# A change to a kernel

A Trainium2 kernel in raw Bass. Each change is traced through the code before it is run; then its result is given, and at the end why.

## The inputs

From the reference program:

~~~python
kernel_name = 'mk_gps_d2_gnn_r8_7fe35a'
~~~

The reference program's inputs, by name, type and shape:

~~~text
x: float32 [6250, 256]
src: int32 [100000]
dst: int32 [100000]
L0_gnn_w11: float32 [256, 256]
L0_gnn_b11: float32 [256]
L0_gnn_w12: float32 [256, 256]
L0_gnn_b12: float32 [256]
L0_gnn_w21: float32 [256, 256]
L0_gnn_b21: float32 [256]
L0_gnn_w22: float32 [256, 256]
L0_gnn_b22: float32 [256]
L0_mix_wq: float32 [256, 256]
L0_mix_wk: float32 [256, 256]
L0_mix_wv: float32 [256, 256]
L0_mix_wo: float32 [256, 256]
L0_mix_bo: float32 [256]
L0_mix_ln_k_g: float32 [64]
L0_mix_ln_k_b: float32 [64]
L0_mix_ln_v_g: float32 [64]
L0_mix_ln_v_b: float32 [64]
L0_ffn_weight: float32 [256, 256]
L0_ffn_bias: float32 [256]
L1_gnn_W: float32 [256, 64]
L1_gnn_Wl: float32 [4, 64]
L1_gnn_Wr: float32 [4, 64]
L1_gnn_b: float32 [64]
L1_mix_w_norm1: float32 [256]
L1_mix_w_qkv: float32 [256, 768]
L1_mix_w_out: float32 [256, 256]
L1_mix_b_out: float32 [256]
L1_mix_w_norm2: float32 [256]
L1_ffn_gamma: float32 [256]
L1_ffn_beta: float32 [256]
L1_ffn_Wr: float32 [256, 8]
L1_ffn_br: float32 [8]
L1_ffn_W1: float32 [8, 256, 512]
L1_ffn_b1: float32 [8, 512]
L1_ffn_W2: float32 [8, 512, 256]
L1_ffn_b2: float32 [8, 256]
~~~

## The kernel

This version passes the check below. Parts that the changes do not touch are left out, as marked.

~~~python
from contextlib import ExitStack
import concourse.bass as bass
from concourse import mybir
P = 128
N, D = 6250, 256
E = 100000
EDGE_ROOM = (E + 2 * P - 1) // P * P
TILES = (N + P - 1) // P
TAIL = N - (TILES - 1) * P
NPAD = TILES * P
LANES = 125
COLS = E // LANES
CH = 10
# ... lines 14 to 26 left out
SC = (SLOT_TILES + P - 1) // P
AW = 260
GW = 68
EXPERTS, HID = 8, 512
EX_TILES = ((2 * N + EXPERTS * (P - 1)) // P + 1) // 2 * 2
RING = 8
# ... lines 33 to 48 left out
    def sb(self, name, shape, dt=F32):
        return self.ctx.enter_context(self.nc.sbuf_tensor(f"{self.name}_{name}", shape, dt))
    def ps(self, name, shape=(P, 512), dt=F32):
        return self.ctx.enter_context(self.nc.psum_tensor(f"{self.name}_{name}", list(shape), dt))
    def sem(self, name):
        self.taken.append(self.nc.alloc_semaphore(f"{self.name}_{name}"))
        return self.taken[-1]
# ... lines 56 to 110 left out
def row_to_all(ap, parts=P):
    return ap.partition_broadcast(parts)
def stage_load(nc, m):
    with Stage(nc, "load") as st:
# ... lines 115 to 130 left out
        def _(sp):
# ... lines 132 to 160 left out
            sp.dma_start(m.X[0:TAIL, (TILES - 1) * D:TILES * D], m.x[whole:N, :]).then_inc(x_in, 16)
# ... lines 162 to 170 left out
        def _(pool):
            nc.gpsimd.memset(m.next_i[:, :], NOWHERE).then_inc(next_set, 1)
            nc.gpsimd.memset(m.X[:, (TILES - 1) * D:TILES * D], 0.0).then_inc(x_clear, 1)
# ... lines 174 to 240 left out
def stage_stats(nc, m, name, eps, with_rms=False):
    with Stage(nc, name) as st:
        parts = st.sb("parts", [P, TILES, 6])
        a, b = st.sb("a", [P, TILES]), st.sb("b", [P, TILES])
        var_done, root_done = st.sem("var_done"), st.sem("root_done")
        block = st.block()
        @block.vector
        def _(v):
# ... lines 249 to 265 left out
            v.drain().then_inc(var_done, 1)
            v.wait_ge(root_done, 1)
            nc.vector.reciprocal(m.rstd[:, :], m.rms_out[:, :])
            if with_rms:
# ... lines 270 to 275 left out
                v.drain().then_inc(var_done, 1)
                v.wait_ge(root_done, 2)
                nc.vector.reciprocal(b[:, :], m.rms_out[:, :])
                v.drain()
                nc.vector.tensor_tensor(m.rms_in[:, :], b[:, :], m.rstd[:, :], ALU.mult)
        @block.scalar
        def _(act):
            act.wait_ge(var_done, 1)
            nc.scalar.activation(m.rms_out[:, :], a[:, :], ACT.Sqrt).then_inc(root_done, 1)
            if with_rms:
                act.wait_ge(var_done, 2)
                nc.scalar.activation(m.rms_out[:, :], a[:, :], ACT.Sqrt).then_inc(root_done, 1)
class KeyValueSums:
    W2 = P + 1
    WIDE = 2 * (P + 1) + 2
    def __init__(self, nc, m, st):
        self.nc, self.m = nc, m
        self.xt, self.kn, self.vn = st.sb("kv_xt", [P, D]), st.sb("kv_kn", [P, D]), st.sb("kv_vn", [P, 2, P + 1])
        self.sq, self.mu = st.sb("kv_sq", [P, 2 * D]), st.sb("kv_mu", [P, 16])
        self.s2, self.va, self.rt = (st.sb(f"kv_{n}", [P, 8]) for n in ("s2", "va", "rt"))
# ... lines 296 to 301 left out
    def dve_begin(self, v):
# ... lines 303 to 309 left out
        nc.vector.tensor_tensor(w, w, self.mu[:, :].unsqueeze(2).broadcast_to([P, 16, 64]), ALU.subtract)
        v.drain().then_inc(self.centred, 1)
    def sp_load(self, sp, i):
        if i >= 1:
            sp.wait_ge(self.projected, i)
        sp.dma_start(self.xt[:, :], self.m.xnT[i * P:(i + 1) * P, :]).then_inc(self.xt_in, 16)
# ... lines 316 to 319 left out
    def pe_project(self, pe, i):
# ... lines 321 to 323 left out
        for c in range(2):
            mm = self.nc.tensor.matmul(self.pkv[:, :], self.xt[:, c * P:c * P + P], self.m.wkvT[:, c, :], start=(c == 0),
# ... lines 326 to 332 left out
    def dve_variance(self, v, i):
# ... lines 334 to 339 left out
        nc.vector.tensor_scalar(self.va[:, :], self.s2[:, :], 1.0 / 64, 1e-5, ALU.mult, ALU.add).then_inc(self.root_in, 1)
    def act_root(self, act, i):
# ... lines 342 to 344 left out
        self.nc.scalar.activation(self.rt[:, :], self.va[:, :], ACT.Sqrt).then_inc(self.rooted, 1)
    def dve_norm(self, v, i):
# ... lines 347 to 350 left out
        nc.vector.reciprocal(self.s2[:, :], self.rt[:, :])
# ... lines 352 to 354 left out
        for c in range(2):
            last = nc.vector.tensor_tensor(self.groups(self.vn[:, c, 0:P]), self.groups(self.pkv[:, D + c * P:D + c * P + P]),
                                           r[:, 4 + 2 * c:6 + 2 * c, :], ALU.mult)
        last.then_inc(self.kn_made, 1)
# ... lines 359 to 374 left out
class MixMatrix:
# ... lines 376 to 394 left out
    def pe_rows(self, pe):
        pe.wait_ge(self.spread_made, 1)
        for c in range(2):
            mm = self.nc.tensor.matmul(self.pv[:, c * P:c * P + P], self.spread[:, c * P:c * P + P], self.m.ident[:, :], start=True, stop=True)
# ... lines 399 to 423 left out
    def act_keep(self, act):
        act.wait_ge(self.u_done, 1)
        for c in range(2):
            self.nc.scalar.copy(self.u[c][:, :], self.pu[:, c * D:c * D + D])
# ... lines 428 to 435 left out
    def act_matrix(self, act):
        act.wait_ge(self.m_done, 1)
        for k in range(2):
            self.nc.scalar.copy(self.m.mixM[:, k, :], self.pu[:, k * D:k * D + D])
# ... lines 440 to 448 left out
def bins_of_histogram(nc, v, t, hist, base):
# ... lines 450 to 458 left out
    nc.vector.tensor_tensor(start[:, :], ends[:, :], tot[:, :], ALU.subtract)
# ... lines 460 to 462 left out
    for j in range(CH):
# ... lines 464 to 484 left out
class OrderedBins:
# ... lines 486 to 494 left out
    def pe_order(self, pe):
        nc, m = self.nc, self.m
        pe.wait_ge(self.keyed_made, 1)
        for k, t in enumerate((self.keyed, self.tiles)):
            tr = nc.tensor.transpose(self.ps[0:TILES, k * P:k * P + P], t[:, :], m.ident[:, :])
# ... lines 500 to 509 left out
    def dve_tables(self, v, t, off_i, bin_f, bin_i, bin_out):
# ... lines 511 to 525 left out
        nc.vector.tensor_tensor(self.first[:, :], self.ps[:, TILES:2 * TILES], self.tiles[:, :], ALU.subtract)
# ... lines 527 to 539 left out
        nc.vector.tensor_tensor(self.inside[:, :, :], self.inside[:, :, :], cmp[:, :, :], ALU.subtract)
# ... lines 541 to 545 left out
        nc.vector.tensor_copy(bin_i[:, :], bin_f[:, :]).then_inc(bin_out, 1)
# ... lines 547 to 554 left out
def slot_tables(nc, m, v, t, off_i, end, bin_f, bin_i, bin_out, left, step):
# ... lines 556 to 558 left out
    if step == 0:
# ... lines 560 to 564 left out
        nc.vector.tensor_tensor(below[:, :], a[:, :], below[:, :], ALU.subtract)
# ... lines 566 to 568 left out
    elif step == 1:
# ... lines 570 to 576 left out
        nc.vector.tensor_copy(bin_i[:, :], off[:, :]).then_inc(bin_out, 1)
# ... lines 578 to 590 left out
def one_hot_of_chunk(nc, m, to, c, key):
    bins = m.iota_row[0:LANES, 0:TILES].unsqueeze(1).broadcast_to([LANES, CH, TILES])
    k = cols(key, c * CH, CH).unsqueeze(2).broadcast_to([LANES, CH, TILES])
    return nc.vector.tensor_tensor(to[:, :, :], k, bins, ALU.is_equal)
class Ranking:
    def __init__(self, nc, m, st, key, base, run):
        self.nc, self.m, self.key, self.base, self.run = nc, m, key, base, run
        self.oh = [st.sb(f"rank_oh{s}", [LANES, CH, TILES], BF16) for s in range(2)]
        self.at = st.sb("at", [LANES, CH, TILES])
        self.oh_made, self.before, self.counted, self.after = (
            st.sem(s) for s in ("oh_made", "before", "counted", "after"))
# ... lines 602 to 628 left out
    def dve_rank(self, v, c, s):
# ... lines 630 to 632 left out
        self.nc.vector.tensor_reduce(cols(self.key, c * CH, CH), self.at[:, :, :], X_AXIS, ALU.add)
        v.drain()
class Scatter:
# ... lines 636 to 639 left out
    def columns(self, pool, first, count):
# ... lines 641 to 649 left out
                pool.indirect_dma_start(self.m.edges[self.which].rearrange("(e a) -> e a", a=1),
                                        bass.IndirectOffsetOnAxis(ap=self.idx[:, s, k:k + 1], axis=0),
                                        self.pay[:, s, k:k + 1], None).then_inc(self.sent[s], 16)
        in_twos(pool, count // 8, batch)
        for s in range(2):
# ... lines 655 to 661 stand in the diff
        bin_i = st.sb("bin_i", [P, SC], I32)
        oh = [st.sb(f"oh{k}", [LANES, CH, TILES], BF16) for k in range(RING3)]
        tables = (*(st.sb(n, [P, TILES]) for n in ("tot", "a", "b", "start", "below")), st.sb("ti", [P, TILES], I32),
                  st.sb("off", [P, SC]), st.sb("cmp", [P, SC, TILES]))
        raw, part = (st.sb(n, [P, SC, P], I32) for n in ("raw", "part"))
        loc, nbr = (st.sb(n, [P, SC, P]) for n in ("loc", "nbr"))
        key_i = part[:, :, :].rearrange("p c n -> p (c n)")[0:LANES, 0:COLS]
        down = nbr[:, :, :].rearrange("p c n -> p (c n)")[0:LANES, 0:COLS - 1]
# ... lines 670 to 676 stand in the diff
        ranking, scatter = Ranking(nc, m, st, key, base, tr[0]), Scatter(nc, m, st, 0, rank_i)
        ordered = OrderedBins(nc, m, st)
        (hot_made, hot_used, hist_done, wrong_made, wrong_sum, known, ranked, off_made, slots_ready, slots_turned, var_done,
         root_done, xn_made, xn_turned, rx_made, xt_made) = (st.sem(n) for n in (
             "hot_made", "hot_used", "hist_done", "wrong_made", "wrong_sum", "known", "ranked", "off_made", "slots_ready",
             "slots_turned", "var_done", "root_done", "xn_made", "xn_turned", "rx_made", "xt_made"))
        as_is, bin_out, bin_stored, bin_in, sorted_in = (st.sem(n) for n in ("as_is", "bin_out", "bin_stored", "bin_in", "sorted_in"))
        out_rx, out_xt = st.sems("out_rx"), st.sems("out_xt")
# ... lines 685 to 688 left out
        def _(v):
            nc.vector.tensor_scalar(key_i, m.packed[:, :], BITS + 7, None, ALU.logical_shift_right)
            v.drain()
            nc.vector.tensor_copy(m.key[:, :], key_i)
            v.drain()
            nc.vector.tensor_scalar(key_i, m.packed[:, :], NOWHERE, 7, ALU.bitwise_and, ALU.logical_shift_right)
# ... lines 695 to 700 stand in the diff
                one_hot_of_chunk(nc, m, oh[c % RING3], c, key).then_inc(hot_made, 1)
            nc.vector.tensor_scalar(m.next_i[:, :], m.next_i[:, :], 7, None, ALU.logical_shift_right)
            nc.vector.tensor_tensor(down, key[:, 0:COLS - 1], key[:, 1:COLS], ALU.is_gt)
            v.drain()
            nc.vector.tensor_copy(wrong[:, 0:1], m.next_i[:, :])
            nc.vector.tensor_reduce(wrong[:, 1:2], down, X_AXIS, ALU.add)
            v.drain()
            nc.vector.tensor_tensor(wrong[:, 2:3], key[:, COLS - 1:COLS], wrong[:, 0:1], ALU.is_gt)
# ... lines 709 to 713 left out
            ordered.dve_tables(v, tables, off_i, bin_f, bin_i, bin_out)
            nc.vector.tensor_scalar(va[0:1, 0:1], hist[0:1, CT:CT + 1], 1.0, None, ALU.min)
            v.drain()
            nc.vector.tensor_copy(m.unsorted[:, :], va[0:1, 0:1])
            v.drain().then_inc(known, 1)
            v.wait_ge(known, 1)
            with v.If(v.value_load(m.unsorted[0:1, 0:1], min_val=0, max_val=1) != 0):
                ranking.dve_one_hot(v, t_v, 0, 0)
                def chunk(c, s):
                    ranking.dve_read(v, t_v, c)
                    ranking.dve_rank(v, c, s)
                    if not (isinstance(c, int) and c == CHUNKS - 1):
# ... lines 726 to 728 left out
                with v.Fori(1, CHUNKS // 2 - 1) as q:
                    chunk(q * 2, 0)
                    chunk(q * 2 + 1, 1)
                chunk(CHUNKS - 2, 0)
                chunk(CHUNKS - 1, 1)
# ... lines 734 to 754 stand in the diff
            v.drain()
            nc.vector.tensor_copy(loc[:, :, :], part[:, :, :])
            v.drain()
            nc.vector.tensor_scalar(part[:, :, :], raw[:, :, :], BITS, None, ALU.logical_shift_right)
            for c in range(SC):
                nc.vector.tensor_scalar(loc[:, c, :], loc[:, c, :], bin_f2[:, c:c + 1], None, ALU.add)
# ... lines 761 to 778 stand in the diff
                nc.vector.tensor_copy(t[:, 512:SC * P], tr[2 * k + 1][:, 0:SC * P - 512])
        @block.gpsimd
        def _(pool):
            pool.wait_ge(as_is, 16)
            pool.wait_ge(known, 1)
            with pool.If(pool.value_load(m.unsorted[0:1, 0:1], min_val=0, max_val=1) != 0):
                pool.wait_ge(ranked, 1)
                scatter.columns(pool, 0, COLS)
            pool.wait_ge(off_made, 1)
            for k in range(SC):
                pool.indirect_dma_start(raw[:, k, :], None, m.edges[0].rearrange("(r c) -> r c", c=P),
                                        bass.IndirectOffsetOnAxis(ap=off_i[:, k:k + 1], axis=1)).then_inc(sorted_in, 16)
        @block.tensor
        def _(pe):
# ... lines 793 to 806 stand in the diff
                ranking.pe_begin(pe, t_t)
                def chunk(c, s):
                    ranking.pe_rest(pe, t_t, c, s)
                    if not (isinstance(c, int) and c == CHUNKS - 1):
                        ranking.pe_lanes_above(pe, t_t, c + 1, 1 - s)
                chunk(0, 0)
                chunk(1, 1)
                with pe.Fori(1, CHUNKS // 2 - 1) as q:
                    chunk(q * 2, 0)
                    chunk(q * 2 + 1, 1)
                chunk(CHUNKS - 2, 0)
# ... lines 818 to 848 stand in the diff
            sp.wait_ge(as_is, 16)
            sp.wait_ge(bin_out, 1)
            sp.dma_start(m.bin_dram[0].rearrange("(c p) -> p c", p=P), bin_i[:, :], allow_slow_non_contiguous=True).then_inc(bin_stored, 16)
            sp.wait_ge(bin_stored, 16)
            sp.dma_start(m.bin_row[:, :], m.bin_dram[0].rearrange("(a c) -> a c", a=1)).then_inc(bin_in, 16)
            for i in range(TILES):
                sp.wait_ge(rx_made, i + 1)
                sp.dma_start(m.relu_xn_table[i * P:(i + 1) * P, :], rx[:, i % 2, :]).then_inc(out_rx[i % 2], 16)
                sp.wait_ge(xt_made, i + 1)
                sp.dma_start(m.xnT[i * P:(i + 1) * P, :], xt[:, i % 2, :]).then_inc(out_xt[i % 2], 16)
            for k in range(2):
                sp.wait_ge(out_rx[k], 16 * ((TILES + 1 - k) // 2))
                sp.wait_ge(out_xt[k], 16 * ((TILES + 1 - k) // 2))
            sp.wait_ge(bin_in, 16)
def stage_slots(nc, m):
    with Stage(nc, "slots") as st:
        raw = st.sb("raw", [P, SC, P], I32)
        part = st.sb("part", [P, SC, P], I32)
        loc, nbr, past = st.sb("loc", [P, SC, P]), st.sb("nbr", [P, SC, P]), st.sb("past", [P, SC, P])
        pt = [st.ps(f"pt{k}") for k in range(4)]
        sorted_in, slots_ready, turned, bin_in = (st.sem(s) for s in ("sorted_in", "slots_ready", "turned", "bin_in"))
# ... lines 870 to 877 left out
        def _(sp):
            sp.dma_start(m.bin_row[:, :], m.bin_dram[1].rearrange("(a c) -> a c", a=1)).then_inc(bin_in, 16)
            sp.wait_ge(bin_in, 16)
        @block.vector
        def _(v):
# ... lines 883 to 895 left out
            for k, t in enumerate((m.LOC, m.GI)):
                nc.vector.tensor_copy(t[:, 0:512], pt[2 * k][:, :])
                nc.vector.tensor_copy(t[:, 512:SC * P], pt[2 * k + 1][:, 0:SC * P - 512])
        @block.tensor
        def _(pe):
            pe.wait_ge(slots_ready, 1)
            for k, t in enumerate((loc, nbr)):
                for c in range(SC):
                    nc.tensor.transpose(pt[2 * k + c // 4][:, (c % 4) * P:(c % 4 + 1) * P], t[:, c, :], m.ident[:, :])
            pe.drain().then_inc(turned, 1)
class GroupRanks:
    def __init__(self, nc, m, st, bank):
        self.nc, self.m = nc, m
        self.ge, self.rows = st.sb("ge", [LANES, GC, TILES], BF16), st.sb("rows", [LANES, TILES + 1])
        self.scratch = st.sb("picked", [LANES, COLS])
# ... lines 911 to 944 left out
    def dve_pick(self, v, g):
# ... lines 946 to 948 left out
        nc.vector.tensor_tensor(self.step[:, 1:TILES], q[:, 1:TILES], q[:, 0:TILES - 1], ALU.subtract)
# ... lines 950 to 1058 left out
class RunTables:
    def __init__(self, nc, m, st, sums, turns):
# ... lines 1061 to 1076 left out
        self.bin_f, self.bin_i = st.sb("bin_f", [P, SC]), st.sb("bin_i", [P, SC], I32)
        self.sums, self.turns = sums, turns
        (self.q_in, self.cleared, self.here_made, self.summed, self.at_made, self.turned, self.bin_out,
         self.bin_stored) = (st.sem(n) for n in ("q_in", "cleared", "here_made", "here_summed", "at_made", "turned_at",
# ... lines 1081 to 1085 left out
    def sp_end(self, sp):
        sp.wait_ge(self.bin_out, 1)
        sp.dma_start(self.m.bin_dram[1].rearrange("(c p) -> p c", p=P), self.bin_i[:, :],
                     allow_slow_non_contiguous=True).then_inc(self.bin_stored, 16)
        sp.wait_ge(self.bin_stored, 16)
# ... lines 1091 to 1096 left out
    def pe_turn(self, pe):
        pe.wait_ge(self.at_made, 1)
        for k in range(2):
            tr = self.nc.tensor.transpose(self.turns[0:RUNS, k * GROUPS:(k + 1) * GROUPS], self.at[k],
                                          self.m.ident[0:GROUPS, 0:GROUPS])
# ... lines 1102 to 1104 left out
    def dve_step(self, v, i):
# ... lines 1106 to 1109 left out
        if i == 0:
            v.wait_ge(self.q_in, 16)
            nc.vector.tensor_tensor(self.here[:, :], self.upto[:, 0:TILES], self.upto[:, 1:TILES + 1],
                                    ALU.subtract).then_inc(self.here_made, 1)
# ... lines 1114 to 1132 left out
        elif i == 3:
            prefix(nc, v, a, b)
            nc.vector.tensor_tensor(start[:, :], a[:, :], below[:, :], ALU.subtract)
        elif i == 4:
            nc.vector.tensor_tensor(self.to[:, :], self.to[:, :], start[0:GROUPS, :], ALU.add)
            nc.vector.tensor_tensor(self.by[:, :], self.ends[:, :], self.runs[:, :], ALU.subtract)
# ... lines 1139 to 1142 left out
        elif i in (5, 6, 7, 8):
            slot_tables(nc, m, v, self.tables, m.off_i, SRC_END, self.bin_f, self.bin_i, self.bin_out, m.left, i - 5)
        elif 9 <= i < 17:
# ... lines 1146 to 1148 left out
            for k, t in enumerate((self.frm, self.to)):
                nc.vector.tensor_tensor(self.by[:, 0:TILES - 1], t[:, 1:TILES], t[:, 0:TILES - 1], ALU.subtract)
# ... lines 1151 to 1189 left out
class Rounds:
# ... lines 1191 to 1210 left out
    def act_one_hots(self, act, r):
# ... lines 1212 to 1214 left out
        for k in range(RING):
            t = r * RING + k
            nc.scalar.activation(self.S[:, h, k, :], m.iota_row[:, :], ACT.Square, bias=m.LOC[:, t:t + 1], scale=-1.0)
        act.drain()
        half = self.S[:, h, :, :].rearrange("p k n -> p (k n)")
        nc.scalar.activation(half, half, ACT.Relu, bias=m.ones[:, 0:1], scale=-1.0).then_inc(self.s_made, 1)
# ... lines 1221 to 1225 left out
    def pe_sums(self, pe, r, first, last):
        for k in range(first, last):
# ... lines 1228 to 1231 left out
    def dve_starts(self, v, r):
        return [v.snap(b * AW) for b in bins_of_round(self.nc, self.m, DVE, r)]
    def dve_add(self, v, r, k, start):
        v.drain()
        v.wait_ge(self.summed, r * RING + k + 1)
        acc = cols(self.m.ACC, start, D)
        self.nc.vector.tensor_tensor(acc, acc, self.ps[k % self.NB][:, 0:D], ALU.add).then_inc(self.added, 1)
class NodeNet:
# ... lines 1240 to 1246 left out
    def act_take(self, act, u):
# ... lines 1248 to 1251 left out
        self.nc.scalar.copy(self.hs[:, :], cols(self.m.ACC, at, D)).then_inc(self.taken, 1)
# ... lines 1253 to 1259 left out
    def act_turned(self, act, u):
# ... lines 1261 to 1263 left out
        self.nc.scalar.copy(self.ht[:, :], self.ps[:, 0:D]).then_inc(self.ht_made, 1)
# ... lines 1265 to 1410 left out
def stage_conv2(nc, m):
    with Stage(nc, "conv2") as st:
# ... lines 1413 to 1415 left out
        xt, t, a = (m.packed_room[:, k * D:(k + 1) * D].bitcast(F32) for k in range(3))
        xn, xnt = st.sb("xn", [P, D]), st.sb("xnt", [P, D])
        nb22, both = m.b12r, st.sb("both", [P, D])
        six, mv, root, rstd, eps = st.sb("six", [P, 6]), st.sb("mv", [P, 2]), st.sb("root", [P, 1]), st.sb("rstd", [P, 1]), st.sb("eps", [P, 1])
        sort, tables = GroupSort(nc, m, st, sort_bank), RunTables(nc, m, st, out_bank, sort_bank)
        mix = MixMatrix(nc, m, st, net.hs, net.ht, net.h1, (xn, xnt), (ffn_bank, net_bank))
        weights_in, xt_in, var_made, rooted, xn_made, xn_turned, xnt_made, ffn_ps, ffn_read = (
            st.sem(n) for n in ("weights_in", "xt_in", "var_made", "rooted", "xn_made", "xn_turned", "xnt_made", "ffn_ps", "ffn_read"))
# ... lines 1424 to 1431 left out
        def _(sp):
# ... lines 1433 to 1439 left out
            for r in range(LAST + 1):
                if here(g := turn_of(r, 2, GROUPS)):
                    sort.sp_store(sp, g)
                if here(u := turn_of(r, START + 1)):
# ... lines 1444 to 1446 left out
                    sp.dma_start(xt[:, :], m.xnT[bass.ds(at, P), :]).then_inc(xt_in, 16)
# ... lines 1448 to 1450 left out
        def _(act):
            rounds.act_one_hots(act, 0)
            for r in range(LAST + 1):
# ... lines 1454 to 1463 left out
                if here(u := turn_of(r, START + 4)):
                    act.wait_ge(var_made, u + 1)
                    if u >= 1:
                        act.wait_ge(xn_made, u)
                    nc.scalar.activation(root[:, :], mv[:, 1:2], ACT.Sqrt, bias=eps[:, 0:1]).then_inc(rooted, 1)
                if here(u := turn_of(r, START + 5)):
                    act.wait_ge(xn_turned, u + 1)
                    if u >= 1:
                        act.wait_ge(ffn_ps, u)
                    nc.scalar.copy(xnt[:, :], ffn_bank[:, 0:D]).then_inc(xnt_made, 1)
# ... lines 1474 to 1476 left out
        def _(pe):
            def turn_xn(u):
                pe.wait_ge(xn_made, u + 1)
# ... lines 1480 to 1483 left out
                tr.then_inc(xn_turned, 1)
# ... lines 1485 to 1529 left out
        def _(v):
# ... lines 1531 to 1546 left out
            def norm(u):
# ... lines 1548 to 1550 left out
                if u >= 1:
                    v.wait_ge(xn_turned, u)
                v.drain()
                nc.vector.tensor_scalar(xn[:, :], x, mv[:, 0:1], rstd[:, :], ALU.subtract, ALU.mult).then_inc(xn_made, 1)
# ... lines 1555 to 1606 left out
def stage_rms(nc, m):
    with Stage(nc, "rms") as st:
        a, b = st.sb("a", [P, TILES]), st.sb("b", [P, TILES])
        mw1p = st.sb("mw1p", [P, 2])
        var_done, root_done, late = st.sem("var_done"), st.sem("root_done"), st.sem("late")
        block = st.block()
        @block.sync
        def _(sp):
            chunks = lambda w: w.rearrange("(c p) n -> p c n", p=P)
            sp.dma_start(mw1p[:, :], m.mw1.rearrange("(c p) -> p c", p=P), allow_slow_non_contiguous=True).then_inc(late, 16)
# ... lines 1617 to 1619 left out
        def _(v):
# ... lines 1621 to 1632 left out
            v.drain().then_inc(var_done, 1)
            v.wait_ge(root_done, 1)
# ... lines 1635 to 1641 left out
            v.drain().then_inc(var_done, 1)
            v.wait_ge(root_done, 2)
# ... lines 1644 to 1650 left out
        def _(act):
            act.wait_ge(var_done, 1)
            nc.scalar.activation(m.rms_out[:, :], a[:, :], ACT.Sqrt).then_inc(root_done, 1)
            act.wait_ge(var_done, 2)
            nc.scalar.activation(m.rms_out[:, :], a[:, :], ACT.Sqrt).then_inc(root_done, 1)
def stage_attn_kv(nc, m, runs):
    W2 = P + 1
    with Stage(nc, "akv") as st:
        two = lambda n, w: [st.sb(f"{n}{s}", [P, w]) for s in range(2)]
        xr, xt, g, low, ex, kp = two("xr", D), two("xt", D), two("g", 72), two("low", D), two("ex", D), two("kp", D)
        vp = [st.sb(f"vp{s}", [P, 2, W2]) for s in range(2)]
        kv_sum = st.sb("kv_sum", [P, 2 * W2])
        pt, pk, pg = ([st.ps(f"{n}{s}") for s in range(2)] for n in ("pt", "pk", "pg"))
        psum_kv = st.ps("kv")
        xr_made, turned, xt_made, projected, low_made, ex_made, kp_made, vp_made, g_made, used, vones, sums = (
            st.sem(n) for n in ("xr_made", "turned", "xt_made", "projected", "low_made", "ex_made", "kp_made", "vp_made",
                                "g_made", "used", "vones", "sums"))
        out_xt, out_g = st.sems("out_xt"), st.sems("out_g")
# ... lines 1669 to 1671 left out
        def _(v):
# ... lines 1673 to 1675 left out
            def norm(i, s):
# ... lines 1677 to 1679 left out
                nc.vector.tensor_scalar(xr[s][:, :], cols(m.X, i * D, D), cols(m.mean, i, 1), cols(m.rms_in, i, 1),
                                        ALU.subtract, ALU.mult).then_inc(xr_made, 1)
# ... lines 1682 to 1707 left out
        def _(act):
            act.wait_ge(vones, 1)
            def turned_out(i, s):
                act.wait_ge(turned, i + 1)
                if reused(i):
                    act.wait_ge(projected, i - 1)
                    act.wait_ge(out_xt[s], dma_count_before(i, s))
                held(act, ta)
                nc.scalar.copy(xt[s][:, :], pt[s][:, 0:D]).then_inc(xt_made, 1)
            def tile(i, s, rows):
# ... lines 1718 to 1726 left out
                nc.scalar.activation(g[s][:, :], pg[s][:, 0:72], ACT.Copy, scale=cols(m.rms_out, i, 1)).then_inc(g_made, 1)
                nc.scalar.activation(cols(m.EL, i * 4, 4), pg[s][:, 68:72], ACT.Copy, scale=cols(m.rms_out, i, 1))
                nc.scalar.copy(vp[s][:, :, 0:P], pg[s][:, D:2 * D].rearrange("p (c n) -> p c n", c=2)).then_inc(vp_made, 1)
# ... lines 1730 to 1736 left out
        def _(pe):
            nc.tensor.matmul(psum_kv[:, 0:2 * W2], m.ones[:, :], m.zeros[:, 0:2 * W2], start=True, stop=False, skip_group_check=True)
            def turn(i, s):
                pe.wait_ge(xr_made, i + 1)
                if reused(i):
                    pe.wait_ge(xt_made, i - 1)
                held(pe, tt)
                for c in range(2):
                    tr = nc.tensor.transpose(pt[s][:, c * P:c * P + P], xr[s][:, c * P:c * P + P], m.ident[:, :])
                tr.then_inc(turned, 1)
# ... lines 1747 to 1754 left out
            def tile(i, s, rows):
# ... lines 1756 to 1759 left out
                pe.wait_ge(xt_made, i + 1)
# ... lines 1761 to 1782 left out
        def _(sp):
            def tile(i, s, rows):
                sp.wait_ge(xt_made, i + 1)
                held(sp, ts)
                sp.dma_start(m.xrT[bass.ds(i * P, P), :], xt[s][:, :]).then_inc(out_xt[s], 16)
# ... lines 1788 to 1791 left out
            for s in range(2):
                sp.wait_ge(out_xt[s], dma_count(TILES - 1 - s, s))
                sp.wait_ge(out_g[s], dma_count(TILES - 1 - s, s))
class QueriesBeside:
    W = P + 4
    def __init__(self, nc, m, st, bank, out_bank):
# ... lines 1798 to 1800 left out
        self.xt, self.low, self.ex, self.qp, self.o, self.ot, self.h, self.t = (
            st.sb(n, [P, D]) for n in ("xt", "low", "ex", "qp", "o", "ot", "h", "t"))
        self.xb = [st.sb(f"xb{s}", [P, D]) for s in range(2)]
        self.den, self.z, self.shift = st.sb("den", [P, 2, 4]), st.sb("z", [P, 2, 4]), st.sb("shift", [P, TILES])
        self.six, self.mv, self.ms, self.rt, self.eps = (st.sb(n, [P, w]) for n, w in (("six", 6), ("mv", 2), ("ms", 1), ("rt", 1), ("eps", 1)))
        self.q, self.po = bank, out_bank
        (self.weights_in, self.scaled, self.xt_in, self.q_ps, self.ex_made, self.qp_made, self.n_ps, self.o_made, self.t_ps,
         self.ot_made, self.po_ps, self.xn_made, self.h_made, self.ms_made, self.rooted) = (
            st.sem(n) for n in ("weights_in", "scaled", "xt_in", "q_ps", "ex_made", "qp_made", "n_ps", "o_made", "t_ps",
                                "ot_made", "po_ps", "xn_made", "h_made", "ms_made", "rooted"))
    def sp_all(self, sp):
        m = self.m
        chunks = lambda w: w.rearrange("(c p) n -> p c n", p=P)
        sp.dma_start(self.mw1p[:, :], m.mw1.rearrange("(c p) -> p c", p=P), allow_slow_non_contiguous=True).then_inc(self.weights_in, 16)
# ... lines 1815 to 1818 left out
        for i in range(TILES):
            if i >= 1:
                sp.wait_ge(self.q_ps, i)
            sp.dma_start(self.xt[:, :], m.xrT[i * P:(i + 1) * P, :]).then_inc(self.xt_in, 16)
        sp.wait_ge(self.xt_in, TILES * 16)
    def dve_begin(self, v):
# ... lines 1825 to 1830 left out
        v.drain().then_inc(self.scaled, 1)
    def pe_queries(self, pe, i):
        pe.wait_ge(self.xt_in, i * 16 + 16)
        if i == 0:
            pe.wait_ge(self.scaled, 1)
# ... lines 1836 to 1842 left out
    def act_exponents(self, act, i):
# ... lines 1844 to 1848 left out
        self.nc.scalar.activation(self.ex[:, :], self.low[:, :], ACT.Exp, scale=-1.0).then_inc(self.ex_made, 1)
# ... lines 1850 to 1883 left out
    def act_turned(self, act, i):
# ... lines 1885 to 1887 left out
        self.nc.scalar.copy(self.ot[:, :], self.po[:, 0:D]).then_inc(self.ot_made, 1)
# ... lines 1889 to 1893 left out
    def act_norm(self, act, i):
        m = self.m
        if i == 0:
            act.wait_ge(self.scaled, 1)
        if i >= 2:
            act.wait_ge(self.h_made, i - 1)
        self.nc.scalar.activation(self.xb[i % 2][:, :], m.X[:, i * D:(i + 1) * D], ACT.Identity, scale=m.rstd[:, i:i + 1],
                                  bias=self.shift[:, i:i + 1]).then_inc(self.xn_made, 1)
    def dve_biased(self, v, i):
        v.wait_ge(self.xn_made, i + 1)
# ... lines 1904 to 1920 left out
    def act_root(self, act, i):
        act.wait_ge(self.ms_made, i + 1)
        self.nc.scalar.activation(self.rt[:, :], self.ms[:, :], ACT.Sqrt, bias=self.eps[:, 0:1]).then_inc(self.rooted, 1)
# ... lines 1924 to 1932 left out
def stage_gat(nc, m):
    with Stage(nc, "gat") as st:
# ... lines 1935 to 1971 left out
        def _(act):
            for r in range(-DEEP, ROUNDS):
                if here(i := turn_of(r, 6)):
                    asked.act_root(act, i)
                if there(r + 3):
# ... lines 1977 to 1979 left out
                    nc.scalar.copy(flat(ST, (r + 3) % 2), pst[:, :]).then_inc(st_made, 1)
# ... lines 1981 to 1984 left out
                if there(r + 1):
# ... lines 1986 to 1988 left out
                    nc.scalar.copy(flat(S, (r + 1) % 2), flat(SB, (r + 1) % DEEP)).then_inc(s_made, 1)
                if here(i := turn_of(r, 1)):
                    asked.act_norm(act, i)
                if there(r + 4):
# ... lines 1993 to 2000 left out
                    nc.scalar.activation(flat(SB, h), flat(SB, h), ACT.Relu, bias=m.ones[:, 0:1], scale=-1.0).then_inc(sb_made, 1)
                if there(r + 2):
# ... lines 2003 to 2006 left out
                    nc.scalar.activation(M[:, g * RING:(g + 1) * RING, D:AW], lk[:, r % 2, :, :], ACT.Exp).then_inc(e_made, 1)
# ... lines 2008 to 2052 left out
        def _(v):
# ... lines 2054 to 2066 left out
            def add(r, k):
# ... lines 2068 to 2072 left out
                nc.vector.tensor_tensor(acc, acc, ps[k % NB][:, 0:AW], ALU.add).then_inc(added, 1)
            for r in range(-DEEP, ROUNDS):
# ... lines 2075 to 2112 left out
                for q in range(4):
                    if there(r + 1):
                        last = nc.vector.tensor_tensor(Mg[:, :, 64 * q:64 * q + 64], msg[:, g1 * RING:(g1 + 1) * RING, 0:64],
                                                       Mg[:, :, D + q:D + q + 1].broadcast_to([P, RING, 64]), ALU.mult)
                        if q == 3:
                            last.then_inc(m_made, 1)
# ... lines 2119 to 2124 left out
def stage_heads_to_router(nc, m):
    with Stage(nc, "heads") as st:
        GROUP, OS, ES, TS = 7, 8, 4, 4
        rs = st.sb("rs", [P, TILES, 4])
        o, low, ex = st.sb("o", [P, OS, D]), st.sb("low", [P, ES, D]), st.sb("ex", [P, ES, D])
        parts = st.sb("parts", [P, TILES, 6])
        a, b, q, root, shift = (st.sb(n, [P, TILES]) for n in ("a", "b", "q", "root", "shift"))
        t, u, xm, xt = (st.sb(n, [P, TS, D]) for n in ("t", "u", "xm", "xt"))
# ... lines 2133 to 2135 left out
        pt = [st.ps(f"pt{k}") for k in range(2)]
        pl = st.ps("pl")
        o_made, low_made, ex_made, o_read, x_made, var_made, root_made, scaled, t_made, u_made, xm_made = (
            st.sem(n) for n in ("o_made", "low_made", "ex_made", "o_read", "x_made", "var_made", "root_made", "scaled",
                                "t_made", "u_made", "xm_made"))
        turned, xt_made, l_made, zeroed, zero_out = (st.sem(n) for n in ("turned", "xt_made", "l_made", "zeroed", "zero_out"))
# ... lines 2142 to 2146 left out
        def _(v):
# ... lines 2148 to 2166 left out
            def scale_and_shift(g):
# ... lines 2168 to 2171 left out
                nc.vector.scalar_tensor_tensor(out=shift[:, n], in0=m.mean[:, n], scalar=-1.0, in1=m.rstd[:, n],
                                               op0=ALU.mult, op1=ALU.mult).then_inc(scaled, 1)
# ... lines 2174 to 2202 left out
        def _(act):
            for j in range(TILES + 19):
                if there(j - 2):
                    i = j - 2
                    act.wait_ge(o_made, i + 1)
                    nc.scalar.activation(low[:, i % ES, :], o[:, i % OS, :], ACT.Relu, scale=-1.0).then_inc(low_made, 1)
                if there(j - 3):
# ... lines 2210 to 2213 left out
                    nc.scalar.activation(ex[:, i % ES, :], low[:, i % ES, :], ACT.Exp, scale=-1.0).then_inc(ex_made, 1)
# ... lines 2215 to 2219 left out
                if there(j - 16):
                    i = j - 16
                    act.wait_ge(scaled, i // GROUP + 1)
# ... lines 2223 to 2225 left out
                    nc.scalar.activation(t[:, i % TS, :], x_of(i), ACT.Identity, scale=m.rstd[:, i:i + 1],
                                         bias=shift[:, i:i + 1]).then_inc(t_made, 1)
                if there(j - 18):
# ... lines 2229 to 2232 left out
                    nc.scalar.copy(xt[:, i % TS, :], pt[i % 2][:, 0:D]).then_inc(xt_made, 1)
# ... lines 2234 to 2249 left out
        def _(pe):
            for j in range(TILES + 1):
                if there(j):
                    pe.wait_ge(xm_made, j + 1)
                    if j >= 2:
                        pe.wait_ge(xt_made, j - 1)
# ... lines 2256 to 2258 left out
                if there(j - 1):
                    i = j - 1
                    pe.wait_ge(xt_made, i + 1)
# ... lines 2262 to 2431 left out
def stage_experts(nc, m):
    with Stage(nc, "experts") as st:
        two = lambda n, w: [st.sb(f"{n}{s}", [P, w]) for s in range(2)]
        xe, xt, hb, hg, ht, y = two("xe", D), two("xt", D), two("hb", HID), two("hg", HID), two("ht", HID), two("y", D)
        pt, ph, pg, po = ([st.ps(f"{n}{s}") for s in range(2)] for n in ("pt", "ph", "pg", "po"))
        x_in, turned, xt_made, h_ps, hb_made, hg_made, h_turned, ht_made, y_ps, y_made, stored = (
            st.sems("x_in"), *(st.sem(n) for n in ("turned", "xt_made", "h_ps", "hb_made", "hg_made", "h_turned",
# ... lines 2439 to 2467 left out
        def _(pe):
# ... lines 2469 to 2485 left out
            def tile(t, s):
                e_last, e = experts_of(PE, t)
                pe.wait_ge(x_in[s], dma_count(t, s))
                if reused(t):
                    pe.wait_ge(xt_made, t - 1)
# ... lines 2491 to 2496 left out
                pe.wait_ge(xt_made, t + 1)
# ... lines 2498 to 2510 left out
        def _(act):
            def turned_h(t, s):
# ... lines 2513 to 2516 left out
                nc.scalar.copy(ht[s][:, :], pg[s][:, :]).then_inc(ht_made, 1)
            def tile(t, s):
# ... lines 2519 to 2522 left out
                nc.scalar.copy(xt[s][:, :], pt[s][:, 0:D]).then_inc(xt_made, 1)
# ... lines 2524 to 2605 left out
    def sb(name, shape, dt=F32):
        return dense.enter_context(nc.sbuf_tensor(name, shape, dt))
# ... lines 2608 to 2626 left out
    m.parts = sb("parts", [P, TILES * 6])
# ... lines 2628 to 2634 left out
        def sb(name, shape, dt=F32):
            return graph.enter_context(nc.sbuf_tensor(name, shape, dt))
# ... lines 2637 to 2640 left out
        m.bin_row = sb("bin_row", [1, SC * P], I32)
        m.ACC = sb("ACC", [P, TILES * AW])
# ... lines 2643 to 2650 left out
        def sb(name, shape, dt=F32):
            return experts.enter_context(nc.sbuf_tensor(name, shape, dt))
# ... lines 2653 to 2663 left out
def gps_program(nc, args, out):
    with ExitStack() as ctx:
# ... lines 2666 to 2669 left out
        def sb(name, shape, dt=F32):
            return ctx.enter_context(nc.sbuf_tensor(name, shape, dt))
        def dram(name, shape, dt=F32):
            return nc.dram_tensor(name, shape, dt).ap()
        m.relu_xn_table = dram("relu_xn_table", [NPAD, D])
        m.conv1_table = dram("conv1_table", [NPAD, D])
        m.attn_table = dram("attn_table", [NPAD, GW])
        m.xnT = dram("xnT", [NPAD, D])
# ... lines 2678 to 2684 left out
        m.bin_dram = [nc.dram_tensor(f"bins_by_{e}", [SC * P], I32).ap() for e in ("dst", "src")]
        m.X = sb("X", [P, TILES * D])
        m.ident = sb("ident", [P, P])
# ... lines 2688 to 2701 left out
        m.mean, m.rstd, m.rms_in, m.rms_out = (
            sb(n, [P, TILES]) for n in ("mean", "rstd", "rms_in", "rms_out"))
# ... lines 2704 to 2724 left out
~~~

## The check

Each version is built for the chip and then run in the instruction-level simulator with its race detector on. The run must end, and the outputs must be finite and agree with the reference within bounds. A version can fail by a data race, a semaphore race, a deadlock, NaN or inf, wrong values, a read of memory that it has not written, or a refusal by the build. The simulator fills memory that was never written with NaN and refuses most reads of bytes that still belong to an earlier tile.

## Change 1, to the kernel above

~~~diff
--- before.py
+++ after.py
@@ -655,7 +655,7 @@
             pool.wait_ge(self.sent[s], count * 8)
 def stage_begin(nc, m):
     with Stage(nc, "begin") as st:
-        CHUNKS, RING3, KEEP = COLS // CH, 3, 4
+        CHUNKS, RING3, KEEP, LATER = COLS // CH, 3, 6, 34
         key = st.sb("key", [LANES, COLS])
         base = st.sb("base", [P, CH, TILES])
         off_i, bin_f = st.sb("off_i", [P, SC], I32), st.sb("bin_f", [P, SC])
@@ -670,7 +670,8 @@
         rank_i = st.sb("rank_i", [LANES, COLS], I32)
         wrong, bin_f2 = st.sb("wrong", [LANES, 4]), st.sb("bin_f2", [P, SC])
         parts = st.sb("parts", [P, TILES, 6])
-        va, vb = st.sb("va", [P, TILES]), st.sb("vb", [P, TILES])
+        va, vb, shift = (st.sb(n, [P, TILES]) for n in ("va", "vb", "shift"))
+        scaled = st.sem("scaled")
         xn, rx, xt = (st.sb(n, [P, w, D]) for n, w in (("xn", KEEP), ("rx", 2), ("xt", 2)))
         hist, tr = st.ps("hist"), [st.ps(f"tr{k}") for k in range(4)]
         pt = [st.ps(f"pt{k}") for k in range(2)]
@@ -695,6 +696,26 @@
             v.drain()
             nc.vector.tensor_copy(key[:, :], key_i)
             v.drain()
+            for i in range(TILES):
+                nc.vector.bn_stats(parts[:, i, :], m.X[:, i * D:(i + 1) * D])
+            v.drain()
+            f = lambda k: parts[:, :, k]
+            nc.vector.tensor_tensor(va[:, :], f(1), f(4), ALU.add)
+            nc.vector.tensor_tensor(vb[:, :], f(1), f(4), ALU.subtract)
+            nc.vector.tensor_tensor(m.rms_out[:, :], f(2), f(5), ALU.add)
+            v.drain()
+            nc.vector.tensor_scalar(m.mean[:, :], va[:, :], 0.5, None, ALU.mult)
+            nc.vector.scalar_tensor_tensor(out=vb[:, :], in0=vb[:, :], scalar=0.25, in1=vb[:, :], op0=ALU.mult, op1=ALU.mult)
+            v.drain()
+            nc.vector.scalar_tensor_tensor(out=vb[:, :], in0=m.rms_out[:, :], scalar=1.0 / D, in1=vb[:, :], op0=ALU.mult, op1=ALU.add)
+            v.drain()
+            nc.vector.tensor_scalar(va[:, :], vb[:, :], 1e-5, None, ALU.add)
+            v.drain().then_inc(var_done, 1)
+            v.wait_ge(root_done, 1)
+            nc.vector.reciprocal(m.rstd[:, :], m.rms_out[:, :])
+            v.drain()
+            nc.vector.scalar_tensor_tensor(out=shift[:, :], in0=m.mean[:, :], scalar=-1.0, in1=m.rstd[:, :], op0=ALU.mult,
+                                           op1=ALU.mult).then_inc(scaled, 1)
             for c in range(CHUNKS):
                 if c >= RING3:
                     v.wait_ge(hot_used, c - RING3 + 1)
@@ -734,21 +755,6 @@
                 nc.vector.tensor_copy(rank_i[:, :], key[:, :]).then_inc(ranked, 1)
             nc.vector.tensor_scalar(bin_f2[:, :], bin_f[:, :], -float(P), None, ALU.mult)
             v.drain().then_inc(off_made, 1)
-            for i in range(TILES):
-                nc.vector.bn_stats(parts[:, i, :], m.X[:, i * D:(i + 1) * D])
-            v.drain()
-            f = lambda k: parts[:, :, k]
-            nc.vector.tensor_tensor(va[:, :], f(1), f(4), ALU.add)
-            nc.vector.tensor_tensor(vb[:, :], f(1), f(4), ALU.subtract)
-            nc.vector.tensor_tensor(m.rms_out[:, :], f(2), f(5), ALU.add)
-            v.drain()
-            nc.vector.tensor_scalar(m.mean[:, :], va[:, :], 0.5, None, ALU.mult)
-            nc.vector.scalar_tensor_tensor(out=vb[:, :], in0=vb[:, :], scalar=0.25, in1=vb[:, :], op0=ALU.mult, op1=ALU.mult)
-            v.drain()
-            nc.vector.scalar_tensor_tensor(out=vb[:, :], in0=m.rms_out[:, :], scalar=1.0 / D, in1=vb[:, :], op0=ALU.mult, op1=ALU.add)
-            v.drain()
-            nc.vector.tensor_scalar(va[:, :], vb[:, :], 1e-5, None, ALU.add)
-            v.drain().then_inc(var_done, 1)
             ordered.dve_units(v)
             v.wait_ge(sorted_in, 16 * SC)
             nc.vector.tensor_scalar(part[:, :, :], raw[:, :, :], NOWHERE, None, ALU.bitwise_and)
@@ -761,18 +767,6 @@
             v.drain()
             nc.vector.tensor_copy(nbr[:, :, :], part[:, :, :])
             v.drain().then_inc(slots_ready, 1)
-            v.wait_ge(root_done, 1)
-            nc.vector.reciprocal(m.rstd[:, :], m.rms_out[:, :])
-            v.drain()
-            for i in range(TILES):
-                x, k = m.X[:, i * D:(i + 1) * D], i % KEEP
-                if i >= KEEP:
-                    v.wait_ge(xn_turned, i - KEEP + 1)
-                    v.wait_ge(rx_made, i - KEEP + 1)
-                nc.vector.tensor_scalar(xn[:, k, :], x, m.mean[:, i:i + 1], m.rstd[:, i:i + 1],
-                                        ALU.subtract, ALU.mult).then_inc(xn_made, 1)
-                nc.vector.tensor_scalar(m.ACC[:, i * AW:i * AW + D], x, m.mean[:, i:i + 1], m.rstd[:, i:i + 1],
-                                        ALU.subtract, ALU.mult)
             v.wait_ge(slots_turned, 1)
             for k, t in enumerate((m.LOC, m.GI)):
                 nc.vector.tensor_copy(t[:, 0:512], tr[2 * k][:, :])
@@ -793,14 +787,25 @@
             def edge_of_sum(start):
                 return nc.tensor.matmul(hist[:, 0:CT], m.ones_bf[0:LANES, :], m.zeros_bf[0:LANES, 0:CT], start=start,
                                         stop=not start, skip_group_check=True)
+            def turn(i):
+                pe.wait_ge(xn_made, i + 1)
+                if i >= 2:
+                    pe.wait_ge(xt_made, i - 1)
+                for c in range(2):
+                    last = nc.tensor.transpose(pt[i % 2][:, c * P:c * P + P], xn[:, i % KEEP, c * P:c * P + P], m.ident[:, :])
+                last.then_inc(xn_turned, 1)
             edge_of_sum(True)
             for c in range(CHUNKS):
                 pe.wait_ge(hot_made, c + 1)
                 nc.tensor.matmul(hist[:, 0:CT], m.ones_bf[0:LANES, :], flat(oh[c % RING3]), start=False, stop=False,
                                  skip_group_check=True).then_inc(hot_used, 1)
+                if c % 3 == 2 and c // 3 < CHUNKS // 3:
+                    turn(c // 3)
             edge_of_sum(False).then_inc(hist_done, 1)
             pe.wait_ge(wrong_made, 1)
             nc.tensor.matmul(hist[:, CT:CT + 1], m.ones[0:LANES, :], wrong[:, 3:4], start=True, stop=True).then_inc(wrong_sum, 1)
+            for i in range(CHUNKS // 3, LATER):
+                turn(i)
             ordered.pe_order(pe)
             pe.wait_ge(known, 1)
             with pe.If(pe.value_load(m.unsorted[0:1, 0:1], min_val=0, max_val=1) != 0):
@@ -818,31 +823,37 @@
                 chunk(CHUNKS - 1, 1)
                 ranking.pe_end()
             ordered.pe_place(pe)
+            for i in range(LATER, TILES):
+                turn(i)
             pe.wait_ge(slots_ready, 1)
             for k, t in enumerate((loc, nbr)):
                 for c in range(SC):
                     last = nc.tensor.transpose(tr[2 * k + c // 4][:, (c % 4) * P:(c % 4 + 1) * P], t[:, c, :], m.ident[:, :])
             last.then_inc(slots_turned, 1)
-            for i in range(TILES):
-                pe.wait_ge(xn_made, i + 1)
-                if i >= 2:
-                    pe.wait_ge(xt_made, i - 1)
-                for c in range(2):
-                    last = nc.tensor.transpose(pt[i % 2][:, c * P:c * P + P], xn[:, i % KEEP, c * P:c * P + P], m.ident[:, :])
-                last.then_inc(xn_turned, 1)
         @block.scalar
         def _(act):
             act.wait_ge(var_done, 1)
             nc.scalar.activation(m.rms_out[:, :], va[:, :], ACT.Sqrt).then_inc(root_done, 1)
-            for i in range(TILES):
-                act.wait_ge(xn_made, i + 1)
+            act.wait_ge(scaled, 1)
+            for i in range(TILES + 2):
+                if i < TILES:
+                    x, k = m.X[:, i * D:(i + 1) * D], i % KEEP
+                    if i >= KEEP:
+                        act.wait_ge(xn_turned, i - KEEP + 1)
+                    nc.scalar.activation(xn[:, k, :], x, ACT.Identity, scale=m.rstd[:, i:i + 1],
+                                         bias=shift[:, i:i + 1]).then_inc(xn_made, 1)
+                    if i >= 2:
+                        act.wait_ge(out_rx[i % 2], i // 2 * 16)
+                    nc.scalar.activation(rx[:, i % 2, :], x, ACT.Relu, scale=m.rstd[:, i:i + 1],
+                                         bias=shift[:, i:i + 1]).then_inc(rx_made, 1)
+                    nc.scalar.activation(m.ACC[:, i * AW:i * AW + D], x, ACT.Identity, scale=m.rstd[:, i:i + 1],
+                                         bias=shift[:, i:i + 1])
                 if i >= 2:
-                    act.wait_ge(out_rx[i % 2], i // 2 * 16)
-                nc.scalar.activation(rx[:, i % 2, :], xn[:, i % KEEP, :], ACT.Relu).then_inc(rx_made, 1)
-                act.wait_ge(xn_turned, i + 1)
-                if i >= 2:
-                    act.wait_ge(out_xt[i % 2], i // 2 * 16)
-                nc.scalar.copy(xt[:, i % 2, :], pt[i % 2][:, 0:D]).then_inc(xt_made, 1)
+                    j = i - 2
+                    act.wait_ge(xn_turned, j + 1)
+                    if j >= 2:
+                        act.wait_ge(out_xt[j % 2], j // 2 * 16)
+                    nc.scalar.copy(xt[:, j % 2, :], pt[j % 2][:, 0:D]).then_inc(xt_made, 1)
         @block.sync
         def _(sp):
             sp.dma_start(m.edges[0][0:E].rearrange("(p c) -> p c", p=LANES), m.packed[:, :]).then_inc(as_is, 16)
~~~

### Trace

1. The diff, hunk by hunk.
 - Hunk 1: `KEEP` goes 4 to 6 and `LATER` = 34 is new. `CHUNKS` = 800 // 10 = 80, and `TILES` = 49.
 - Hunk 2: adds SBUF `shift` [P, 49] and semaphore `scaled`. `xn` grows to 6 slots of 256 fp32.
 - Hunk 3: the vector statistics block (`parts`, `va`, `vb`, `m.mean`, `m.rms_out`, `m.rstd`, `shift`) now stands before the one-hot loop.
 - Hunk 4: removes the statistics from their old place.
 - Hunk 5: removes the vector loop that wrote `xn` and `m.ACC`, with its waits on `root_done`, `xn_turned` and `rx_made`.
 - Hunk 6: PE gets `turn(i)`, called for tiles 0..25 inside the histogram loop and 26..33 before `ordered.pe_order`.
 - Hunk 7: PE turns 34..48 after `pe_place`. ScalarE now writes `xn`, `rx`, `m.ACC` and, two tiles later, `xt`. The sync block's first line is context only.

2. Space. `xn` grows by 2 * 256 * 4 = 2048 bytes per partition and `shift` by 196 bytes. The total cannot be formed from the printed lines, and the growth is small.

3. Statistics. `bn_stats` reads `m.X`, which an earlier stage fills; the old code also read it here with no semaphore of this stage. The `Stage` class that joins stages is left out. Within the block, each dependent pair has `v.drain()` between: `parts` then `f(k)`, `va`/`vb` then the mean and square, `vb` then `va`. `v.drain().then_inc(var_done, 1)` precedes the ScalarE read of `va`. `v.wait_ge(root_done, 1)` precedes the reciprocal of `m.rms_out`. A drain separates `m.rstd` from the `shift` instruction, whose completion raises `scaled`. Statistics data is ordered.

4. Does the later write `va[0:1, 0:1]` collide with ScalarE's read of `va`? That read raises `root_done` on completion, and the vector engine waited for it before the one-hots. Closed.

5. Operands. `activation` with `scale=m.rstd[:, i:i + 1]` and `bias=shift[:, i:i + 1]` computes func(scale * in + bias), as the Trainium skill's ScalarE page gives it. That is x * rstd - mean * rstd, the same value as before up to rounding. `Relu` of that equals relu of the normalised value. All operands are SBUF [P, 1] or [P, 256] fp32. Legal and equal in meaning.

6. Slots of `xn`. Tile 6 writes slot 0 after `act.wait_ge(xn_turned, 1)`, so the transposes of tile 0 are done. Tile 48 writes slot 0 after `xn_turned` >= 43, tile 42 turned. `rx` no longer reads `xn`, so dropping the `rx_made` wait removes no needed order. Closed.

7. Slots of `pt`. PE `turn(2)` writes `pt[0]` after `xt_made` >= 1, tile 0 copied out. `turn(48)` waits for `xt_made` >= 47, tile 46. ScalarE copies tile j after `xn_turned` >= j + 1. Closed.

8. Slots of `rx`. Tile 2 writes `rx[:, 0, :]` after `act.wait_ge(out_rx[0], 16)`. This is the store of tile 0. The memory order holds, but the wait now sits on the path to `xn_made` for tile 3, because ScalarE issues in order. The question is whether the store of tile 0 can happen in time.

9. Who raises `out_rx[0]`? Only the sync loop: `sp.dma_start(m.relu_xn_table[i * P:(i + 1) * P, :], rx[:, i % 2, :]).then_inc(out_rx[i % 2], 16)`. The last hunk ends at old line 848, the `m.packed` load, and the printed code resumes at 849, so nothing is hidden between. The sync queue then has `sp.wait_ge(as_is, 16)`, `sp.wait_ge(bin_out, 1)`, the store of `bin_i`, `sp.wait_ge(bin_stored, 16)`, the row load, and only then the loop. No tile is stored until `bin_out` is 1.

10. Who raises `bin_out` in this stage? `ordered.dve_tables(v, tables, off_i, bin_f, bin_i, bin_out)`, at its copy into `bin_i`. The vector engine reaches it only after all 80 one-hot chunks, each with `v.wait_ge(hot_used, c - RING3 + 1)` from c = 3 on. Moreover `dve_tables` reads `self.ps[:, TILES:2 * TILES]`, part of what PE makes for `OrderedBins`; the exact wait is left out, but the chunk loop alone is enough for what follows.

11. Run ScalarE by hand.
 - i = 0: `xn` slot 0, `xn_made` = 1, `rx` slot 0, `rx_made` = 1, `m.ACC` tile 0.
 - i = 1: `xn_made` = 2, `rx_made` = 2, `m.ACC` tile 1.
 - i = 2: `xn` slot 2, `xn_made` = 3, then `act.wait_ge(out_rx[0], 16)`. The value is 0 as long as the sync queue is behind `bin_out`. ScalarE stops here, before its first `xt` copy, which follows in the same iteration with j = 0.

12. Run PE by hand.
 - c = 2: `turn(0)` needs `xn_made` >= 1; passes, `xn_turned` = 1.
 - c = 5: `turn(1)` needs `xn_made` >= 2; passes, `xn_turned` = 2.
 - c = 8: `turn(2)` needs `xn_made` >= 3, which passes, then `pe.wait_ge(xt_made, 1)`. `xt_made` is raised by the copy of tile 0, which ScalarE reaches only after the wait of step 11. It is 0, so PE stops. This is earlier than `turn(3)`, which would also block on `xn_made` >= 4.

13. Run the vector engine. PE has issued the matmuls for c = 0..8, so `hot_used` ends at 9. Chunk c needs c - 2, so c = 11 passes with 9 and c = 12 needs 10. The vector engine stops at c = 12, far short of 80, and never reaches `dve_tables`.

14. The cycle: sync waits for `bin_out` from vector; vector waits for `hot_used` from PE; PE waits for `xt_made` from ScalarE; ScalarE waits for `out_rx[0]` from sync. Can anything break it? `out_rx` comes from `st.sems("out_rx")` of this stage and is raised at that one printed store. The gpsimd block waits for `known`, which the vector engine raises later, and raises only `sorted_in` and the scatter's semaphores. Nothing breaks it. In the earlier version PE reached its transposes only after `slots_ready`, so `bin_out` had long been raised when ScalarE needed a store.

15. Remaining places. `m.ACC` moves to ScalarE, with disjoint columns `i * AW` to `i * AW + D`; no printed line of this stage touches it otherwise. Turns 26..33 and 34..48 cover 0..48 exactly once with the 26 in the loop. The `hist` accumulation and `pt` are separate PSUM tensors, so a transpose between two histogram matmuls does not clear the bits of the `hist` bank.

16. Weighing. Data order, slots, operands and values all hold. The four-way wait cycle of step 14 does not depend on timing: it forms on every schedule, at ScalarE i = 2 and PE c = 8. The forecast is that the run halts in the begin stage with all four engines waiting, before any output exists.

Verdict before the run: it deadlocks (chance of passing: 3 in 100).

### Result

The version deadlocked.

~~~text
DeadlockException: Deadlock detected!
simulate(): machine quiescent with 37 timeline(s) still parked — deadlock:
  core 0 I-1381: parked on SemWait { wait: SyncWait { sync_type: semaphore, id: 136, ant_name: Some("begin_out_rx0"), wait_mode: sem_ge_imm, wait_value: Some(16), wait_reg: None }, receive_overhead_ns: 8 }
  core 0 I-1760: parked on SemWait { wait: SyncWait { sync_type: semaphore, id: 132, ant_name: Some("begin_bin_out"), wait_mode: sem_ge_imm, wait_value: Some(1), wait_reg: None }, receive_overhead_ns: 0 }
  core 0 I-306: parked on SemWait { wait: SyncWait { sync_type: semaphore, id: 116, ant_name: Some("begin_hot_used"), wait_mode: sem_ge_imm, wait_value: Some(10), wait_reg: None }, receive_overhead_ns: 7 }
[cut]
~~~

## Trying a fix

Step 14 found this cycle. The printed waits match steps 9, 11 and 13: `begin_out_rx0` at 16, `begin_bin_out` at 1, `begin_hot_used` at 10; the rest of the message is cut. The sync queue must store tiles before the bin table, which needs no tile order.

~~~diff
--- before.py
+++ after.py
@@ -859,8 +859,4 @@
             sp.dma_start(m.edges[0][0:E].rearrange("(p c) -> p c", p=LANES), m.packed[:, :]).then_inc(as_is, 16)
             sp.wait_ge(as_is, 16)
-            sp.wait_ge(bin_out, 1)
-            sp.dma_start(m.bin_dram[0].rearrange("(c p) -> p c", p=P), bin_i[:, :], allow_slow_non_contiguous=True).then_inc(bin_stored, 16)
-            sp.wait_ge(bin_stored, 16)
-            sp.dma_start(m.bin_row[:, :], m.bin_dram[0].rearrange("(a c) -> a c", a=1)).then_inc(bin_in, 16)
             for i in range(TILES):
                 sp.wait_ge(rx_made, i + 1)
@@ -871,4 +867,8 @@
                 sp.wait_ge(out_rx[k], 16 * ((TILES + 1 - k) // 2))
                 sp.wait_ge(out_xt[k], 16 * ((TILES + 1 - k) // 2))
+            sp.wait_ge(bin_out, 1)
+            sp.dma_start(m.bin_dram[0].rearrange("(c p) -> p c", p=P), bin_i[:, :], allow_slow_non_contiguous=True).then_inc(bin_stored, 16)
+            sp.wait_ge(bin_stored, 16)
+            sp.dma_start(m.bin_row[:, :], m.bin_dram[0].rearrange("(a c) -> a c", a=1)).then_inc(bin_in, 16)
             sp.wait_ge(bin_in, 16)
 def stage_slots(nc, m):
~~~

The `rx` store of tile i - 2 now needs only `xt_made` >= i - 2, which ScalarE raises in iteration i - 1, so its `out_rx` wait at i is always met. PE and the vector engine then reach `bin_out`. Counts and space stay the same. The risk is a left-out line that needs `bin_row` or `bin_in` before the last tiles, or one that uses `m.ACC` as scratch while ScalarE now writes it early; both look unlikely. Chance of passing: 85 in 100.

The patched version passed the check.

The run confirms that the cycle is gone and that nothing left out needs `bin_row` sooner; no chip was tried. The patch cures the fault and gives up the overlap of the row load into `m.bin_row` with the tile stores; the store of `bin_i` had none, since `sp.wait_ge(bin_stored, 16)` stood ahead of the loop. The cause's "must store tiles before" fits only the early tiles: turns up to 33 precede `ordered.pe_order`. The forecast's "needs only `xt_made`" is false: `sp.wait_ge(rx_made, i + 1)` stands there too.

## Why change 1 failed

The deciding rule is read from the code: a wait ahead of a store on one queue delays that store, and with it the engine that waits for the buffer. Before the change, PE began its tile turns only after `slots_ready`, so the histogram never depended on a tile store. The Trainium skill's page on debugging hangs names unsatisfiable semaphore waits as a cause, so a chip would hang too (not run).

The trace in hindsight. The forecast was right, and by the real cause: steps 9 to 14 decided it. One detail of step 9 is false: the sync block's first transfer writes `m.packed` out to `m.edges[0]`, so it is a store and not a load. It raises only `as_is`, so the cycle stands. Step 3 leaned on the `Stage` class and step 10 on the wait inside `dve_tables`, both left out; the cycle needs neither. The pass of the patched version, with the compute hunks unchanged, settles the doubts in steps 2 to 7 and 15 under this check: space, statistics order, slots, operands and the move of `m.ACC` to ScalarE.

To carry over. When work is moved earlier on engines that wait for a store to free a buffer, read the storing queue from its top and check that no wait ahead of that store depends on the work now being held back.
